# Layer 0: overlapping the next pair's q/k projection and stacking with the end of the current attention pass

A Trainium2 kernel in raw Bass, reviewed for correctness before it was run.

## The reference

~~~python
import numpy as np
import jax
import jax.numpy as jnp
def _softmax(x, axis=-1):
    return jax.nn.softmax(x, axis=axis)
def _gelu(x):
    return jax.nn.gelu(x, approximate=True)
def _silu(x):
    return jax.nn.silu(x)
def _sigmoid(x):
    return jax.nn.sigmoid(x)
def _layernorm(x, axis=-1, eps=1e-5):
    m = jnp.mean(x, axis=axis, keepdims=True)
    v = jnp.var(x, axis=axis, keepdims=True)
    return (x - m) / jnp.sqrt(v + eps)
def _scatter_add(tgt, idx, src, axis=0):
    return tgt.at[idx].add(src)
def _segment_sum(src, seg, n):
    return jax.ops.segment_sum(src, seg, n)
kernel_name = 'mk_adj_preln_d2_adj_256_a7e1ba'
def setup_inputs(seed: int = 0):
    np.random.seed(seed)
    _w = jnp.asarray
    def _rec_inputs():
        import jax
        import jax.numpy as jnp
        _gk = jax.random.key(seed)
        x = -0.0005207 + 1.001 * jax.random.normal(jax.random.fold_in(_gk, 1), (8, 2048, 256), jnp.float32)
        _w = (1.0 + jnp.arange(2048, dtype=jnp.float32)) ** -0.5
        _w = _w / _w.mean()
        _pij = jnp.clip(0.00390625 * _w[:, None] * _w[None, :], 0.0, 1.0)
        _a = jax.random.uniform(jax.random.fold_in(_gk, 2), (2048, 2048)) < _pij
        adj = _a.astype(jnp.int32)
        return x, adj
    x, adj = _rec_inputs()
    def _L0_gnn_setup():
        import jax, jax.numpy as jnp
        import numpy as np
        import math
        CHUNK = 256
        NUM_HEADS = 4
        EPS = 1e-05
        key = jax.random.key(seed)
        ks = jax.random.split(key, 12)
        B, N, F = (4, 2048, 256)
        x = jax.random.normal(ks[0], (B, N, F), dtype=jnp.float32)
        adj_matrix = jax.random.randint(ks[1], (N, N), 0, 2, dtype=jnp.int32)
        s = 1.0 / math.sqrt(F)
        Wq = jax.random.normal(ks[2], (F, F), dtype=jnp.float32) * s
        bq = jnp.zeros((F,), dtype=jnp.float32)
        Wk = jax.random.normal(ks[3], (F, F), dtype=jnp.float32) * s
        bk = jnp.zeros((F,), dtype=jnp.float32)
        Wv = jax.random.normal(ks[4], (F, F), dtype=jnp.float32) * s
        bv = jnp.zeros((F,), dtype=jnp.float32)
        Wo = jax.random.normal(ks[5], (F, F), dtype=jnp.float32) * s
        bo = jnp.zeros((F,), dtype=jnp.float32)
        gamma = jnp.ones((F,), dtype=jnp.float32)
        beta = jnp.zeros((F,), dtype=jnp.float32)
        return {'x': x, 'adj_matrix': adj_matrix, 'Wq': Wq, 'bq': bq, 'Wk': Wk, 'bk': bk, 'Wv': Wv, 'bv': bv, 'Wo': Wo, 'bo': bo, 'gamma': gamma, 'beta': beta}
    _L0_gnn_all = _L0_gnn_setup()
    _L0_gnn_in = {k: v for k, v in _L0_gnn_all.items() if k in ('Wq', 'bq', 'Wk', 'bk', 'Wv', 'bv', 'Wo', 'bo', 'gamma', 'beta', )}
    del _L0_gnn_all
    def _L1_gnn_setup():
        import jax, jax.numpy as jnp
        import numpy as np
        IN_DIM = 256
        OUT_DIM = 64
        NUM_HEADS = 4
        ALPHA = 0.2
        NEG_INF = -9000000000000000.0
        key = jax.random.key(seed)
        k1, k2, k3, k4 = jax.random.split(key, 4)
        B, N = (4, 2048)
        h = jax.random.normal(k1, (B, N, IN_DIM), dtype=jnp.float32)
        adj = jax.random.randint(k2, (N, N), 0, 2, dtype=jnp.int32)
        W = jax.random.normal(k3, (IN_DIM, NUM_HEADS * OUT_DIM), dtype=jnp.float32) * (1.0 / np.sqrt(IN_DIM))
        a = jax.random.normal(k4, (2 * OUT_DIM,), dtype=jnp.float32) * (1.0 / np.sqrt(2 * OUT_DIM))
        return {'h': h, 'adj': adj, 'W': W, 'a': a}
    _L1_gnn_all = _L1_gnn_setup()
    _L1_gnn_in = {k: v for k, v in _L1_gnn_all.items() if k in ('W', 'a', )}
    del _L1_gnn_all
    return {
        "x": x,
        "adj": adj,
        "L0_gnn_Wq": _L0_gnn_in["Wq"],
        "L0_gnn_bq": _L0_gnn_in["bq"],
        "L0_gnn_Wk": _L0_gnn_in["Wk"],
        "L0_gnn_bk": _L0_gnn_in["bk"],
        "L0_gnn_Wv": _L0_gnn_in["Wv"],
        "L0_gnn_bv": _L0_gnn_in["bv"],
        "L0_gnn_Wo": _L0_gnn_in["Wo"],
        "L0_gnn_bo": _L0_gnn_in["bo"],
        "L0_gnn_gamma": _L0_gnn_in["gamma"],
        "L0_gnn_beta": _L0_gnn_in["beta"],
        "L1_gnn_W": _L1_gnn_in["W"],
        "L1_gnn_a": _L1_gnn_in["a"],
    }
def reference(x, adj, L0_gnn_Wq, L0_gnn_bq, L0_gnn_Wk, L0_gnn_bk, L0_gnn_Wv, L0_gnn_bv, L0_gnn_Wo, L0_gnn_bo, L0_gnn_gamma, L0_gnn_beta, L1_gnn_W, L1_gnn_a):
    import jax
    import jax.numpy as jnp
    def _L0_gnn_ref(x, adj_matrix, Wq, bq, Wk, bk, Wv, bv, Wo, bo, gamma, beta):
        import jax, jax.numpy as jnp
        import numpy as np
        import math
        CHUNK = 256
        NUM_HEADS = 4
        EPS = 1e-05
        B, N, Fin = x.shape
        H = NUM_HEADS
        Dout = Wq.shape[0]
        Dh = Dout // H
        Nc = N // CHUNK
        q = (x @ Wq.T + bq).reshape(B, N, H, Dh).transpose(0, 2, 1, 3)
        k = (x @ Wk.T + bk).reshape(B, N, H, Dh).transpose(0, 2, 1, 3)
        v = (x @ Wv.T + bv).reshape(B, N, H, Dh).transpose(0, 2, 1, 3)
        kc = k.reshape(B, H, Nc, CHUNK, Dh)
        vc = v.reshape(B, H, Nc, CHUNK, Dh)
        scores = jnp.einsum('bhnd,bhjcd->bhnjc', q, kc) / jnp.sqrt(jnp.asarray(Dh, dtype=q.dtype))
        scores = jnp.clip(scores, -10.0, 10.0)
        mask = adj_matrix.reshape(N, Nc, CHUNK)[None, None]
        scores = jnp.where(mask == 0, jnp.asarray(-10.0, scores.dtype), scores)
        attn = jax.nn.softmax(scores, axis=-1)
        ctx = jnp.einsum('bhnjc,bhjcd->bhnd', attn, vc)
        ctx = ctx.transpose(0, 2, 1, 3).reshape(B, N, Dout)
        out = ctx @ Wo.T + bo
        out = out + x
        mu = jnp.mean(out, axis=-1, keepdims=True)
        var = jnp.mean(jnp.square(out - mu), axis=-1, keepdims=True)
        out = (out - mu) * jax.lax.rsqrt(var + EPS) * gamma + beta
        return out
    def _L1_gnn_ref(h, adj, W, a):
        import jax, jax.numpy as jnp
        import numpy as np
        IN_DIM = 256
        OUT_DIM = 64
        NUM_HEADS = 4
        ALPHA = 0.2
        NEG_INF = -9000000000000000.0
        B, N, _ = h.shape
        H, D = (NUM_HEADS, OUT_DIM)
        q = (h @ W).reshape(B, N, H, D)
        a_src, a_dst = (a[:D], a[D:])
        e_src = jnp.einsum('bnhd,d->bnh', q, a_src)
        e_dst = jnp.einsum('bnhd,d->bnh', q, a_dst)
        e = e_src[:, :, None, :] + e_dst[:, None, :, :]
        e = jnp.where(e >= 0, e, ALPHA * e)
        mask = (adj > 0)[None, :, :, None]
        e = jnp.where(mask, e, NEG_INF)
        attn = jax.nn.softmax(e, axis=2)
        h_prime = jnp.einsum('bijh,bjhd->bihd', attn, q)
        return jax.nn.elu(h_prime.reshape(B, N, H * D))
    h = jnp.maximum(_layernorm(x, axis=-1), 0.0)
    x = x + _L0_gnn_ref(h, adj, L0_gnn_Wq, L0_gnn_bq, L0_gnn_Wk, L0_gnn_bk, L0_gnn_Wv, L0_gnn_bv, L0_gnn_Wo, L0_gnn_bo, L0_gnn_gamma, L0_gnn_beta)
    h = jnp.maximum(_layernorm(x, axis=-1), 0.0)
    x = x + _L1_gnn_ref(h, adj, L1_gnn_W, L1_gnn_a)
    return x
_drawn_inputs = setup_inputs
def setup_inputs(seed=0):
    import zlib
    import numpy as np
    out = dict(_drawn_inputs(seed))
    spreads = {'L0_gnn_bq': (0.0, 0.8),
     'L0_gnn_bk': (0.0, 0.8),
     'L0_gnn_bv': (0.0, 0.1),
     'L0_gnn_bo': (0.0, 0.411),
     'L0_gnn_gamma': (1.0, 0.2),
     'L0_gnn_beta': (0.0, 0.1)}
    factors = {}
    for name, (base, spread) in spreads.items():
        noise = np.random.default_rng([zlib.crc32(name.encode()), seed]).standard_normal(out[name].shape)
        drawn = base * np.exp(spread * noise) if base else spread * noise
        out[name] = jnp.asarray(drawn.astype(out[name].dtype))
    for name, factor in factors.items():
        out[name] = (out[name] * factor).astype(out[name].dtype)
    return out
~~~

## The kernel before

This version passed the check below.

Parts that the change does not touch are left out, as marked.

~~~python
import math
import concourse.bass as bass
from concourse import mybir
from contextlib import ExitStack
ALU = mybir.AluOpType
ACT = mybir.ActivationFunctionType
AX_X = mybir.AxisListType.X
F32 = mybir.dt.float32
F16 = mybir.dt.float16
I32 = mybir.dt.int32
U8 = mybir.dt.uint8
RMAX = bass.bass_isa.ReduceOp.max
P = 128
IW = 512
CHUNK = 256
CLIP = 10.0
EPS = 1e-5
ALPHA = 0.2
BEHIND = 2
LAG = 2
EBUF = 8
def spread(ap, n):
    p, m = ap.shape
    return ap.rearrange("p (a m) -> p a m", a=1).broadcast_to([p, n, m])
def layer0(nc, x, adjT, wqT, bq, wkT, bk, wvT, bv, bv_cols, woT, bo, gamma, beta, near, x1):
    B, N, F = x.shape
    NT = N // P
    KT = F // P
    D = F // 4
    PAIRS = F // (2 * D)
    IB = N // IW
    NCH = N // CHUNK
    JC = CHUNK // P
    assert PAIRS == KT == 2 and 2 * D == P and JC == 2 and NT % EBUF == 0
    STAGES = 6
    NEAR = NT // 2
    LO, HI = math.exp(-CLIP), math.exp(CLIP)
    G_TR, G_V, G_QK, G_WO = KT * NT // 4, NT // 2, 2 * IB, NT // 2
    G_FIRST = G_TR + G_QK + G_V
    G_B = G_QK + G_QK + G_V
    J_B = G_WO + G_TR
    T_IB, T_PR, T_B = NT, IB * NT, PAIRS * IB * NT
    C_IB, C_PR, C_B = NCH, IB * NCH, PAIRS * IB * NCH
    CUT_FIRST, CUT_OTHER = (set(), {1, 3, 5, 7, 9, 11, 13}), {3, 7, 11}
    ADD_FIRST, ADD_OTHER = ({NCH - 1}, {NCH - 1}), set(range(NCH)) - {1, 3, 5}
    assert all(NT - 1 not in s for s in (*CUT_FIRST, CUT_OTHER))
    assert all(NCH - 1 in s for s in (*ADD_FIRST, ADD_OTHER)) and BEHIND <= JC
    def cuts_of(pr, ib):
        return CUT_FIRST[pr] if isinstance(ib, int) and ib == 0 else CUT_OTHER
    def adds_of(pr, ib):
        return ADD_FIRST[pr] if isinstance(ib, int) and ib == 0 else ADD_OTHER
    def count(b, pr, ib, first, other, upto):
        pair = [len(first[k]) + (IB - 1) * len(other) for k in range(PAIRS)]
        base = b * sum(pair) + sum(pair[:pr])
        if isinstance(ib, int) and ib == 0:
            return base + len([t for t in first[pr] if t <= upto])
        before = ib * len(other) + len([t for t in other if t <= upto])
# ... lines 58 to 65 left out
    S_K, S_Q = 8 * 16, 4 * 16
    with ExitStack() as ctx_:
        def sb(name, shape, dt):
            return ctx_.enter_context(nc.sbuf_tensor(name, shape, dt))
        def sem(name):
            return ctx_.enter_context(nc.semaphore(name))
        mask = sb("a_mask", [P, NT, N], U8)
        h = sb("a_h", [P, NT, F], F32)
        xr = sb("a_xr", [P, NT, F], F32)
        o = sb("a_o", [P, NT, F], F32)
        hT = sb("a_hT", [P, KT, N], F32)
        v = sb("a_v", [P, NT, F], F32)
        ctxT = sb("a_ctxT", [P, PAIRS, N], F32)
        q_st = sb("a_q_st", [P, 2, N], F16)
        kh_st = sb("a_kh_st", [P, 2, N], F16)
        kl_st = sb("a_kl_st", [P, 2, N], F16)
        e = sb("a_e", [P, EBUF, 2, IW], F32)
        q_hi, q_lo, k_hi, k_lo = (e[:, EBUF // 2 + i, :, :].rearrange("p a n -> p (a n)").bitcast(F16)
                                  for i in range(4))
        wq, wk = sb("a_wq", [P, KT, F], F32), sb("a_wk", [P, KT, F], F32)
        wv, wo = sb("a_wv", [P, KT, F], F32), sb("a_wo", [P, KT, F], F32)
        bq_c, bk_c = sb("a_bq", [P, PAIRS], F32), sb("a_bk", [P, PAIRS], F32)
        bv_r, bo_r = sb("a_bv", [P, F], F32), sb("a_bo", [P, F], F32)
        gamma_r, beta_r = sb("a_gamma", [P, F], F32), sb("a_beta", [P, F], F32)
        both = sb("a_both", [P, 2, 2, IW], F32)
        h_sum = sb("a_h_sum", [P, KT, NCH], F32)
        v_sum = sb("a_v_sum", [P, PAIRS, NCH], F32)
        bv_c, bv_lo = sb("a_bv_c", [P, PAIRS], F32), sb("a_bv_lo", [P, PAIRS], F32)
        consts = sb("a_consts", [P, 3], F32)
        minus_lo, lo_sum, half_neg = (consts[:, i:i + 1] for i in range(3))
        part = sb("a_part", [P, IW], F32)
# ... lines 97 to 103 left out
        sc = ctx_.enter_context(nc.psum_tensor("a_sc", [P, 4, IW], F32))
        num = ctx_.enter_context(nc.psum_tensor("a_num", [P, 2, IW], F32))
        den = ctx_.enter_context(nc.psum_tensor("a_den", [P, IW], F32))
        pj = ctx_.enter_context(nc.psum_tensor("a_pj", [P, IW], F32))
# ... lines 108 to 119 left out
        rstd_ready = sem("a_rstd_ready")
        shift_ready = sem("a_shift_ready")
        kept = sem("a_kept")
        h_ready = sem("a_h_ready")
        o_ready = sem("a_o_ready")
        bias_added = sem("a_bias_added")
        group_ready = sem("a_group_ready")
        group_free = sem("a_group_free")
        behind_ready = sem("a_behind_ready")
        behind_free = sem("a_behind_free")
        hi_ready = sem("a_hi_ready")
        k_stacked, q_stacked = sem("a_k_stacked"), sem("a_q_stacked")
        q_begun = sem("a_q_begun")
        scores_ready = sem("a_scores_ready")
        exp_ready = sem("a_exp_ready")
        cut = sem("a_cut")
        cut_here = sem("a_cut_here")
        p_ready = sem("a_p_ready")
        both_ready = sem("a_both_ready")
        den_made = sem("a_den_made")
        h_summed = sem("a_h_summed")
        v_sum_ready = sem("a_v_sum_ready")
        v_sum_made = sem("a_v_sum_made")
        bv_scaled = sem("a_bv_scaled")
        p_used = sem("a_p_used")
        ln_ready = sem("a_ln_ready")
        inverse_ready = sem("a_inverse_ready")
        chunk_free = sem("a_chunk_free")
        ctx_added = sem("a_ctx_added")
        ctx_done = sem("a_ctx_done")
        post_step = sem("a_post_step")
        out_ready = sem("a_out_ready")
        block = ctx_.enter_context(nc.Block())
        def stage(t):
            k, half = (t % STAGES) // 2, t % 2
            if k == 0:
                return e[:, 2 * half:2 * half + 2, :, :].rearrange("p a b n -> p (a b n)").bitcast(I32)
            if k == 1:
                return ctxT[:, half, :].bitcast(I32)
            return o[:, half * NT // 2:(half + 1) * NT // 2, :].rearrange("p t f -> p (t f)").bitcast(I32)
        def near_tile(t):
            return v[:, (t % NEAR) * 2:(t % NEAR) * 2 + 2, :].rearrange("p a f -> p (a f)").bitcast(U8)[:, 0:N]
        def rows_of(dram, b):
            return dram[bass.ds(b, 1), :, :].rearrange("a (t p) f -> p (a t) f", p=P)
        def g_qk1(b):
            return b * G_B + G_FIRST
        def g_qk_next(b):
            return b * G_B + G_FIRST + G_QK
        def g_v_next(b):
            return b * G_B + G_FIRST + G_QK + G_QK
        def j_wo(b):
            return b * J_B - G_WO
# ... lines 172 to 174 left out
        def _(sp):
            sp.dma_start(h[:], rows_of(x, 0)).then_inc(x_in, 16)
            for w, src in ((wq, wqT), (wk, wkT), (wv, wvT), (wo, woT)):
                sp.dma_start(w[:], src.rearrange("(k p) n -> p k n", p=P)).then_inc(weights_in, 16)
            for c, src in ((bq_c, bq), (bk_c, bk), (bv_c, bv_cols)):
                sp.dma_start(c[:], src).then_inc(weights_in, 16)
            for r, src in ((bv_r, bv), (bo_r, bo), (gamma_r, gamma), (beta_r, beta)):
                sp.dma_start(r[:], src.rearrange("(a n) -> a n", a=1).broadcast_to([P, F])).then_inc(weights_in, 16)
            def store_near(t):
                sp.wait_ge(mask_built, 2 * (t + 1))
                sp.dma_start(near[t * P:(t + 1) * P, :], near_tile(t)).then_inc(near_stored[t % NEAR], 16)
            for t in range(NT):
                if t >= STAGES:
                    store_near(t - STAGES)
                sp.dma_start(stage(t), adjT[t * P:(t + 1) * P, :]).then_inc(adj_in[t % STAGES], 16)
            for t in range(NT - STAGES, NT):
                store_near(t)
            def stack(g):
                sp.wait_ge(group_free, g + 4 + IB)
                for hd in range(2):
                    mine = slice(hd * D, (hd + 1) * D)
                    for dst, src in ((kh_st, k_hi), (kl_st, k_lo)):
                        sp.dma_start(dst[0:D, hd, :], src[mine, :]).then_inc(k_stacked, 16)
                        sp.dma_start(dst[D:P, hd, :], src[mine, :]).then_inc(k_stacked, 16)
                for cols, free, done in ((slice(0, IW), IB + 1, q_begun), (slice(IW, N), 2 * IB, q_stacked)):
                    sp.wait_ge(group_free, g + 4 + free)
                    for hd in range(2):
                        mine = slice(hd * D, (hd + 1) * D)
                        sp.dma_start(q_st[0:D, hd, cols], q_hi[mine, cols]).then_inc(done, 16)
                        sp.dma_start(q_st[D:P, hd, cols], q_lo[mine, cols]).then_inc(done, 16)
            def store(b):
                sp.wait_ge(out_ready, b + 1)
                sp.sem_inc(waited, 1)
                sp.dma_start(rows_of(x1, b), o[:]).then_inc(x1_stored, 16)
            def batch(b, first, nxt):
                if nxt:
                    if first:
                        sp.wait_ge(group_free, G_TR + 4)
                    else:
                        sp.wait_ge(behind_free, j_wo(b) + 1)
                        sp.sem_inc(waited, 1)
                    sp.dma_start(h[:], rows_of(x, b + 1)).then_inc(x_in, 16)
                if not first:
                    store(b - 1)
                sp.dma_start(xr[:], rows_of(x, b)).then_inc(xr_in, 16)
                stack(g_qk1(b))
                if nxt:
                    stack(g_qk_next(b))
            sp.sem_inc(x1_stored, 16)
            stack(G_TR)
# ... lines 225 to 259 left out
            batch(B - 1, False, False)
            make_rstd(2 * B - 1, rstd_o)
        @block.scalar
        def _(act):
            nc.scalar.preload_act_table_set("natural_log_exp_and_others")
            act.sem_inc(ln_ready, 1)
            def make_h(t):
                nc.scalar.activation(h[:, t, :], h[:, t, :], ACT.Relu, bias=shift_x[:, t:t + 1],
                                     scale=rstd_x[:, t:t + 1]).then_inc(h_ready, 1)
            def make_o(t):
                nc.scalar.activation(o[:, t, :], xr[:, t, :], ACT.Relu, bias=shift_r[:, t:t + 1],
                                     scale=rstd_r[:, t:t + 1]).then_inc(o_ready, 1)
            def high_halves(first, pr):
                for g in range(G_QK):
                    to, bias = ((k_hi, bk_c), (q_hi, bq_c))[g // IB]
                    act.wait_ge(group_ready, first + g + 1)
                    nc.scalar.activation(to[:, (g % IB) * IW:(g % IB + 1) * IW], sc[:, g % 4, :], ACT.Identity,
                                         bias=bias[:, pr:pr + 1]).then_inc(hi_ready, 1)
            def invert(done):
                act.wait_ge(den_made, done + 3)
                act.wait_ge(ctx_added, done + 1)
                nc.scalar.activation(part[:], den[:], ACT.Ln, bias=lo_sum).then_inc(ln_ready, 1)
                act.wait_ge(ln_ready, done + 2)
                nc.scalar.activation(part[:], part[:], ACT.Exp, scale=-1.0).then_inc(inverse_ready, 1)
            def cut_low(at, jt):
                slot = e[:, jt % EBUF, :, :]
                act.wait_ge(exp_ready, at + 1)
                nc.scalar.activation(slot, slot, ACT.Relu, bias=minus_lo).then_inc(cut, 1)
            def scale_v_sums(b):
                act.wait_ge(v_sum_ready, b + 1)
                for pr in range(PAIRS):
                    last = nc.scalar.activation(v_sum[:, pr, :], den[:, pr * NCH:(pr + 1) * NCH], ACT.Identity,
                                                bias=bv_lo[:, pr:pr + 1], scale=LO)
                last.then_inc(v_sum_made, 1)
            def attend(b, pr, nxt):
                t0, c0 = b * T_B + pr * T_PR, b * C_B + pr * C_PR
                def block_of(ib, first):
                    for jt in range(NT):
                        at = t0 + ib * T_IB + jt
                        act.wait_ge(scores_ready, at + 1)
                        act.wait_ge(p_used, at + (2 if jt % JC == 0 else 1))
                        if first and jt == EBUF // 2:
                            act.wait_ge(q_stacked, (b * PAIRS + pr + 1) * S_Q)
                        nc.scalar.activation(e[:, jt % EBUF, :, :], sc[:, 2 * (jt % 2):2 * (jt % 2) + 2, :],
                                             ACT.Exp, scale=float(D) ** -0.5).then_inc(exp_ready, 1)
                        if not (first and jt == 0) and jt - 1 not in cuts_of(pr, ib):
                            cut_low(at - 1, (jt - 1) % NT)
                        if first and pr == 1:
                            if nxt:
                                make_h(jt)
                            make_o(jt)
                        if jt % JC == 0 and not (first and jt < LAG * JC):
                            invert(c0 + ib * C_IB + jt // JC - LAG)
                if pr == 1:
                    act.wait_ge(xr_in, 16 * b + 16)
                    act.wait_ge(kept, b + 1)
                    if nxt:
                        act.wait_ge(shift_ready, b + 2)
                block_of(0, True)
                with act.Fori(1, IB) as ib:
                    block_of(ib, False)
                cut_low(t0 + T_PR - 1, NT - 1)
                for c in range(LAG):
                    invert(c0 + C_PR - LAG + c)
            def batch(b, nxt):
                attend(b, 0, nxt)
                act.wait_ge(p_used, EBUF + b * T_B + T_PR)
                high_halves(g_qk1(b), 1)
                act.wait_ge(x1_stored, 16 * b + 16)
                attend(b, 1, nxt)
                if nxt:
                    act.wait_ge(p_used, EBUF + b * T_B + T_B)
                    high_halves(g_qk_next(b), 0)
                    scale_v_sums(b + 1)
            act.wait_ge(shift_ready, 1)
            for t in range(NT):
                make_h(t)
            act.wait_ge(weights_in, 176)
            high_halves(G_TR, 0)
            act.wait_ge(const_ready, 4)
            act.wait_ge(bv_scaled, 1)
            scale_v_sums(0)
            act.wait_ge(mask_built, 2 * NT)
            with act.Fori(0, B - 1) as b:
                batch(b, True)
            batch(B - 1, False)
        @block.vector
        def _(dve):
            dve.sem_inc(group_free, 4)
            dve.sem_inc(chunk_free, 2)
            dve.sem_inc(ctx_added, 1)
            dve.sem_inc(behind_free, 1)
            def stats_of(src, t):
                nc.vector.bn_stats(stats[:, t, :], src[:, t, :]).then_inc(stats_made, 1)
            def aggregate(k):
                dve.wait_ge(stats_made, (k + 1) * NT)
# ... lines 356 to 366 left out
            def move_hT(g):
                dve.wait_ge(group_ready, g + 1)
                nc.vector.tensor_copy(hT[:, g % KT, (g // KT) * IW:(g // KT + 1) * IW],
                                      sc[:, g % 4, :]).then_inc(group_free, 1)
            def low_half(first, g, pr, halves):
                hi, lo, bias = ((k_hi, k_lo, bk_c), (q_hi, q_lo, bq_c))[g // IB]
                cols = slice((g % IB) * IW, (g % IB + 1) * IW)
                dve.wait_ge(hi_ready, halves + g + 1)
                nc.vector.scalar_tensor_tensor(lo[:, cols], sc[:, g % 4, :], bias[:, pr:pr + 1],
                                               hi[:, cols], ALU.add, ALU.subtract).then_inc(group_free, 1)
            def move_v(first, g):
                dve.wait_ge(group_ready, first + g + 1)
                nc.vector.tensor_tensor(v[:, 2 * g:2 * g + 2, :], sc[:, g % 4, :].rearrange("p (a f) -> p a f", a=2),
                                        spread(bv_r[:], 2), ALU.add).then_inc(group_free, 1)
            def sum_h():
                nc.vector.reduce_sum(h_sum[:], hT[:].rearrange("p k (c n) -> p k c n", c=NCH),
                                     axis=AX_X).then_inc(h_summed, 1)
            def weigh(b, pr, at, ib, jt):
                slot = e[:, jt % EBUF, :, :]
                if jt in cuts_of(pr, ib):
                    dve.wait_ge(exp_ready, at + 1)
# ... lines 388 to 391 left out
                nc.vector.scalar_tensor_tensor(slot, slot, HI - LO, spread(mask[:, jt, bass.ds(ib * IW, IW)], 2),
                                               ALU.min, ALU.mult).then_inc(p_ready, 1)
            def add_tiles(at, done, jt):
                dve.wait_ge(p_ready, at + 1)
                dve.wait_ge(den_made, done + 1)
                nc.vector.tensor_tensor(both[:, (jt // JC) % 2, :, :], e[:, (jt - 1) % EBUF, :, :], e[:, jt % EBUF, :, :],
                                        ALU.add).then_inc(both_ready, 1)
            def normalise(done, pr, c, cols, fresh):
                dve.wait_ge(p_used, EBUF + JC * (done + 1))
                dve.wait_ge(inverse_ready, done + 1)
                nc.vector.scalar_tensor_tensor(part[:], num[:, c % 2, :], v_sum[:, pr, c:c + 1],
                                               part[:], ALU.add, ALU.mult).then_inc(chunk_free, 1)
                dve.wait_ge(chunk_free, done + 3)
                if fresh:
                    nc.vector.tensor_copy(cols, part[:]).then_inc(ctx_added, 1)
                else:
                    nc.vector.tensor_tensor(cols, cols, part[:], ALU.add).then_inc(ctx_added, 1)
            def add_context(b, g, j):
                dve.wait_ge(behind_ready, j + 1)
# ... lines 411 to 427 left out
            def attend(b, pr, first_b, nxt):
                t0, c0 = b * T_B + pr * T_PR, b * C_B + pr * C_PR
                end_last = pr == 0 and not first_b
                def block_of(ib, first, last):
                    for jt in range(NT):
                        if jt % JC == 0 and not (first and jt < LAG * JC):
                            c = jt // JC - LAG
                            cols = ctxT[:, pr, bass.ds((ib if c >= 0 else ib - 1) * IW, IW)]
                            normalise(c0 + ib * C_IB + c, pr, c % NCH, cols, c == 0)
                        weigh(b, pr, t0 + ib * T_IB + jt, ib, jt)
                        if jt % JC == JC - 1 and jt // JC in adds_of(pr, ib):
                            add_tiles(t0 + ib * T_IB + jt, c0 + ib * C_IB + jt // JC, jt)
                        if first and end_last:
                            if jt == 0:
                                dve.wait_ge(bias_added, 2 * b)
# ... lines 443 to 450 left out
                            if jt >= G_WO + 2:
                                for t in range(3 * (jt - G_WO - 2), min(3 * (jt - G_WO - 1), NT)):
                                    centre(t)
                        if last and end_last and jt < NT // 2:
                            if jt == 0:
                                dve.wait_ge(rstd_ready, 2 * b + 1)
                            finish(b - 1, 2 * jt)
                            done = finish(b - 1, 2 * jt + 1)
                            if jt == NT // 2 - 1:
                                done.then_inc(out_ready, 1)
                        if last and pr == 0 and nxt and jt >= NT // 2:
                            if jt == NT // 2:
                                dve.wait_ge(x_in, 16 * b + 32)
                            stats_of(h, 2 * jt - NT)
                            stats_of(h, 2 * jt - NT + 1)
                        if last and pr == 1 and nxt and jt < G_TR:
                            move_hT_group(jt, j_tr(b, first_b) + jt)
                block_of(0, True, False)
                with dve.Fori(1, IB - 1) as ib:
                    block_of(ib, False, False)
                block_of(IB - 1, False, True)
                if pr == 0 and nxt:
                    aggregate(2 * b + 1)
                for c in range(NCH - LAG, NCH):
                    normalise(c0 + C_PR - NCH + c, pr, c, ctxT[:, pr, N - IW:N], False)
                if pr == 0 and nxt:
                    make_shift(2 * b + 1)
            def batch(b, first, nxt):
                dve.wait_ge(v_sum_made, b + 1)
                attend(b, 0, first, nxt)
                for g in range(G_QK):
                    low_half(g_qk1(b), g, 1, (2 * b + 1) * G_QK)
                attend(b, 1, first, nxt)
                nc.vector.drain().then_inc(ctx_done, 1)
                if nxt:
                    keep()
                    for g in range(G_QK):
                        low_half(g_qk_next(b), g, 0, (2 * b + 2) * G_QK)
                    dve.wait_ge(behind_free, j_wo(b + 1) + 1)
                    sum_h()
                    for g in range(G_V):
                        move_v(g_v_next(b), g)
                else:
                    dve.wait_ge(bias_added, 2 * b + 2)
                    for g in range(G_WO):
                        add_context(b, g, j_wo(b + 1) - G_TR + g)
                        stats_of_o(g, j_wo(b + 1) - G_TR + g)
                    aggregate(2 * b + 1)
                    dve.wait_ge(mv_ready, 2 * b + 2)
# ... lines 500 to 512 left out
            for t in range(NT):
# ... lines 514 to 521 left out
                if t == 2 + G_TR // 2:
                    dve.wait_ge(weights_in, 176)
                    nc.vector.tensor_scalar(bv_lo[:], bv_c[:], CHUNK * LO, None, ALU.mult).then_inc(bv_scaled, 1)
                    dve.wait_ge(group_free, G_TR + 4)
                    sum_h()
                if t >= NT - G_QK:
                    low_half(G_TR, t - (NT - G_QK), 0, 0)
            for k in range(NEAR):
                dve.wait_ge(near_stored[k], 32)
            for g in range(G_V):
                move_v(G_TR + G_QK, g)
            batch(0, True, True)
            with dve.Fori(1, B - 1) as b:
# ... lines 535 to 537 left out
        def _(pe):
# ... lines 539 to 541 left out
            def group(g):
                pe.wait_ge(group_free, g + 1)
            def transpose_h(first, tiles):
                for g in range(G_TR):
# ... lines 546 to 551 left out
                    last.then_inc(group_ready, 1)
            def project_qk(first, pr, groups):
                for g in groups:
                    group(first + g)
# ... lines 556 to 570 left out
            def project_context(g, j):
                pe.wait_ge(behind_free, j + 1)
                for k in range(2):
                    t = 2 * g + k
                    for pr in range(PAIRS):
                        last = nc.tensor.matmul(pj[:, k * F:(k + 1) * F], ctxT[:, pr, t * P:(t + 1) * P],
                                                wo[:, pr, :], start=(pr == 0), stop=(pr == PAIRS - 1))
                last.then_inc(behind_ready, 1)
            def transpose_next(g, j):
# ... lines 580 to 584 left out
            def score(ib, jt):
                rows = slice(jt * P, (jt + 1) * P)
                for hd in range(2):
                    out = sc[:, 2 * (jt % 2) + hd, :]
                    q = q_st[:, hd, bass.ds(ib * IW, IW)]
                    nc.tensor.matmul(out, kh_st[:, hd, rows], q, start=True, stop=False)
                    last = nc.tensor.matmul(out, kl_st[:, hd, rows], q, start=False, stop=True)
                last.then_inc(scores_ready, 1)
            def sum_v(b):
                pe.wait_ge(h_summed, b + 1)
                for pr in range(PAIRS):
                    for kt in range(KT):
                        last = nc.tensor.matmul(den[:, pr * NCH:(pr + 1) * NCH], wv[:, kt, pr * P:(pr + 1) * P],
                                                h_sum[:, kt, :], start=(kt == 0), stop=(kt == KT - 1))
                last.then_inc(v_sum_ready, 1)
            def apply(at, done, jt, pr, inc):
                c = (jt // JC) % 2
                if jt % JC == 0:
                    pe.wait_ge(chunk_free, done + 1)
                pe.wait_ge(p_ready, at + 1)
                for hd in range(2):
                    last = nc.tensor.matmul(num[hd * D:(hd + 1) * D, c, :],
                                            v[:, jt, pr * P + hd * D:pr * P + (hd + 1) * D],
                                            e[:, jt % EBUF, hd, :], start=(jt % JC == 0), stop=(jt % JC == JC - 1))
                if inc:
                    last.then_inc(p_used, inc)
            def sum_added(done, c, added):
                pe.wait_ge(both_ready, added)
                pe.wait_ge(ln_ready, done + 1)
                for hd in range(2):
                    last = nc.tensor.matmul(den[hd * D:(hd + 1) * D, :], ones[:], both[:, c % 2, hd, :],
                                            start=True, stop=True)
                last.then_inc(den_made, 1)
            def sum_tiles(at, done, jt):
                pe.wait_ge(p_ready, at + 1)
                pe.wait_ge(ln_ready, done + 1)
                for k in range(JC):
                    for hd in range(2):
                        last = nc.tensor.matmul(den[hd * D:(hd + 1) * D, :], ones[:],
                                                e[:, (jt - 1 + k) % EBUF, hd, :], start=(k == 0), stop=(k == JC - 1))
                last.then_inc(den_made, 1)
            def attend(b, pr, first_b, nxt, free_at):
                t0, c0 = b * T_B + pr * T_PR, b * C_B + pr * C_PR
                pe.wait_ge(k_stacked, (b * PAIRS + pr + 1) * S_K)
                pe.wait_ge(q_begun, (b * PAIRS + pr + 1) * S_Q)
                for k in range(2):
                    pe.wait_ge(group_free, free_at + 2 * k - 2)
                    score(0, k)
                if pr == 0:
                    pe.wait_ge(v_sum_made, b + 1)
                def follow(ib, jt):
                    at, chunk = t0 + ib * T_IB + jt, c0 + ib * C_IB + jt // JC
                    c = (jt // JC) % NCH
                    added = jt < 0 or c in adds_of(pr, ib)
                    if jt % JC == JC - 1:
                        if added:
                            sum_added(chunk, c, adds(b, pr, ib, jt // JC))
                        else:
                            sum_tiles(at, chunk, jt % NT)
                    apply(at, chunk, jt % NT, pr, 1 if added else (2 if jt % JC == JC - 1 else 0))
                def block_of(ib, first, last):
                    for jt in range(NT):
                        if jt + 2 < NT or not last:
                            pe.wait_ge(exp_ready, t0 + ib * T_IB + jt + 1)
                            if jt + 2 == NT:
                                pe.wait_ge(q_stacked, (b * PAIRS + pr + 1) * S_Q)
                            score(ib + (jt + 2) // NT, (jt + 2) % NT)
                        elif pr == 0 or nxt:
                            pe.wait_ge(exp_ready, t0 + ib * T_IB + jt + 1)
                            if pr and jt + 2 == NT:
                                pe.wait_ge(behind_free, j_wo(b + 1) + 1)
                            k = 2 * (jt + 2 - NT)
                            project_qk((g_qk1, g_qk_next)[pr](b), 1 - pr, (k, k + 1))
                        if not (first and jt < BEHIND):
                            follow(ib, jt - BEHIND)
                        if first and pr == 0 and not first_b and jt < G_WO:
                            project_context(jt, j_wo(b) + jt)
                        if last and pr == 1 and nxt and jt < G_TR:
                            if jt == 0:
                                pe.wait_ge(h_ready, (b + 2) * NT)
                            transpose_next(jt, j_tr(b, first_b) + jt)
                block_of(0, True, False)
                with pe.Fori(1, IB - 1) as ib:
                    block_of(ib, False, False)
                block_of(IB - 1, False, True)
                for k in range(BEHIND):
                    follow(IB, k - BEHIND)
            def batch(b, first, nxt):
                attend(b, 0, first, nxt, g_qk1(b) + 4)
                project_qk(g_qk1(b), 1, range(IB, G_QK))
                attend(b, 1, first, nxt, g_qk1(b) + G_QK + 4)
                if nxt:
                    project_qk(g_qk_next(b), 0, range(IB, G_QK))
                    project_v(g_v_next(b))
                    sum_v(b + 1)
# ... lines 680 to 684 left out
            pe.wait_ge(weights_in, 176)
            pe.wait_ge(group_free, G_TR + 4)
            project_qk(G_TR, 0, range(G_QK))
            project_v(G_TR + G_QK)
            sum_v(0)
            batch(0, True, True)
# ... lines 691 to 693 left out
def layer1(nc, x1, near, w, a, s_dram, out):
    B, N, F = x1.shape
    NT, KT, D = N // P, F // P, F // 4
    HEADS = F // D
    HW = 2 * IW
    FX = F + 2 * HEADS
    NH = KT * N // HW
    TB = NH * NT
    PB = 4
    TK = IW // P
    G_TR, G_PJ = KT * NT // 4, NT
    G_PREP = G_TR + G_PJ + 2
    G_END = 3
    M_IN = 4
    ROWS, MEAN = G_PREP - 2, G_PREP - 1
# ... lines 709 to 720 left out
    with ExitStack() as ctx_:
        def sb(name, shape, dt):
            return ctx_.enter_context(nc.sbuf_tensor(name, shape, dt))
        def sem(name):
            return ctx_.enter_context(nc.semaphore(name))
# ... lines 726 to 759 left out
        num = ctx_.enter_context(nc.psum_tensor("b_num", [P, 2, 2, IW], F32))
        den = ctx_.enter_context(nc.psum_tensor("b_den", [P, 2, IW], F32))
        pj = ctx_.enter_context(nc.psum_tensor("b_pj", [P, 2, IW], F32))
# ... lines 763 to 907 left out
        def _(act):
# ... lines 909 to 940 left out
            def copy_sums(b, n):
                act.wait_ge(p_used, PB + (b * NH + n + 1) * NT)
                nc.scalar.activation(den_s[:, n % 2, :], den[:, n % 2, :], ACT.Copy).then_inc(sums_copied, 1)
                nc.scalar.activation(num_s[:, n % 2, :, :], num[:, n % 2, :, :], ACT.Copy).then_inc(sums_copied, 1)
# ... lines 945 to 983 left out
        def _(dve):
# ... lines 985 to 1013 left out
            def weigh(b, n, jt):
                dve.wait_ge(p_used, b * TB + n * NT + jt + 1)
                cols = slice((n % 2) * HW, (n % 2 + 1) * HW)
                for k in range(2):
# ... lines 1018 to 1129 left out
        def _(pe):
# ... lines 1131 to 1164 left out
            def batch(b, first, nxt):
# ... lines 1166 to 1172 left out
                for n in range(NH):
# ... lines 1174 to 1179 left out
                    for jt in range(NT):
# ... lines 1181 to 1187 left out
                        for ib in range(2):
                            for k in range(2):
                                c = 2 * k + ib
                                last = nc.tensor.matmul(den[c * 32:(c + 1) * 32, s, :], g32[:, jt, 2 * pr + k, :],
                                                        p[:, jt % PB, k, ib * IW:(ib + 1) * IW],
                                                        start=(jt == 0), stop=end)
                        last.then_inc(p_used, 1)
                        for g_ in behind[n * NT + jt]:
                            if g_ not in at:
                                continue
                            pe.wait_ge(*frees[done])
                            done += 1
                            if g_[0] == "prep":
# ... lines 1201 to 1236 left out
def kernel(**inputs):
# ... lines 1238 to 1243 left out
    def put(name, a):
        a = _np.ascontiguousarray(a)
        arrays[name] = a
        return nc.dram_tensor(name, a.shape, _mybir.dt.from_np(a.dtype), kind="ExternalInput").ap()
    x = _np.asarray(inputs["x"])
    B, N, F = x.shape
# ... lines 1250 to 1257 left out
    x1 = nc.dram_tensor("x1", (B, N, F), f32, kind="Internal").ap()
    near = nc.dram_tensor("near", (N, N), _mybir.dt.uint8, kind="Internal").ap()
    s_rows = nc.dram_tensor("s_rows", (4 * N // P, P), f32, kind="Internal").ap()
    out = nc.dram_tensor("out", (B, N, F), f32, kind="ExternalOutput").ap()
# ... lines 1262 to 1266 left out
~~~

## The change

The change shortens the gap between two attention passes of layer 0. The fp16 halves of k and q move to score slots 2 to 5, which the last block frees earlier. ScalarE and VectorE can then split the k groups between the last two chunk normalisations instead of after them. Stacking of k is divided into two column halves with a new semaphore `k_begun`, so the next pass starts scoring once half of k and the first 512 columns of q have landed.

~~~diff
--- before.py
+++ after.py
@@ -79,10 +79,9 @@
         q_st = sb("a_q_st", [P, 2, N], F16)
         kh_st = sb("a_kh_st", [P, 2, N], F16)
         kl_st = sb("a_kl_st", [P, 2, N], F16)
         e = sb("a_e", [P, EBUF, 2, IW], F32)
-        q_hi, q_lo, k_hi, k_lo = (e[:, EBUF // 2 + i, :, :].rearrange("p a n -> p (a n)").bitcast(F16)
-                                  for i in range(4))
+        k_hi, k_lo, q_hi, q_lo = (e[:, i, :, :].rearrange("p a n -> p (a n)").bitcast(F16) for i in range(2, 6))
         wq, wk = sb("a_wq", [P, KT, F], F32), sb("a_wk", [P, KT, F], F32)
         wv, wo = sb("a_wv", [P, KT, F], F32), sb("a_wo", [P, KT, F], F32)
         bq_c, bk_c = sb("a_bq", [P, PAIRS], F32), sb("a_bk", [P, PAIRS], F32)
         bv_r, bo_r = sb("a_bv", [P, F], F32), sb("a_bo", [P, F], F32)
@@ -128,9 +127,9 @@
         behind_ready = sem("a_behind_ready")
         behind_free = sem("a_behind_free")
         hi_ready = sem("a_hi_ready")
         k_stacked, q_stacked = sem("a_k_stacked"), sem("a_q_stacked")
-        q_begun = sem("a_q_begun")
+        k_begun, q_begun = sem("a_k_begun"), sem("a_q_begun")
         scores_ready = sem("a_scores_ready")
         exp_ready = sem("a_exp_ready")
         cut = sem("a_cut")
         cut_here = sem("a_cut_here")
@@ -152,9 +151,9 @@
         block = ctx_.enter_context(nc.Block())
         def stage(t):
             k, half = (t % STAGES) // 2, t % 2
             if k == 0:
-                return e[:, 2 * half:2 * half + 2, :, :].rearrange("p a b n -> p (a b n)").bitcast(I32)
+                return e[:, 6 * half:6 * half + 2, :, :].rearrange("p a b n -> p (a b n)").bitcast(I32)
             if k == 1:
                 return ctxT[:, half, :].bitcast(I32)
             return o[:, half * NT // 2:(half + 1) * NT // 2, :].rearrange("p t f -> p (t f)").bitcast(I32)
         def near_tile(t):
@@ -189,20 +188,25 @@
                 sp.dma_start(stage(t), adjT[t * P:(t + 1) * P, :]).then_inc(adj_in[t % STAGES], 16)
             for t in range(NT - STAGES, NT):
                 store_near(t)
             def stack(g):
-                sp.wait_ge(group_free, g + 4 + IB)
-                for hd in range(2):
-                    mine = slice(hd * D, (hd + 1) * D)
-                    for dst, src in ((kh_st, k_hi), (kl_st, k_lo)):
-                        sp.dma_start(dst[0:D, hd, :], src[mine, :]).then_inc(k_stacked, 16)
-                        sp.dma_start(dst[D:P, hd, :], src[mine, :]).then_inc(k_stacked, 16)
-                for cols, free, done in ((slice(0, IW), IB + 1, q_begun), (slice(IW, N), 2 * IB, q_stacked)):
-                    sp.wait_ge(group_free, g + 4 + free)
+                def stack_k(cols, groups, done):
+                    sp.wait_ge(group_free, g + 4 + groups)
+                    for hd in range(2):
+                        mine = slice(hd * D, (hd + 1) * D)
+                        for dst, src in ((kh_st, k_hi), (kl_st, k_lo)):
+                            sp.dma_start(dst[0:D, hd, cols], src[mine, cols]).then_inc(done, 16)
+                            sp.dma_start(dst[D:P, hd, cols], src[mine, cols]).then_inc(done, 16)
+                def stack_q(cols, groups, done):
+                    sp.wait_ge(group_free, g + 4 + IB + groups)
                     for hd in range(2):
                         mine = slice(hd * D, (hd + 1) * D)
                         sp.dma_start(q_st[0:D, hd, cols], q_hi[mine, cols]).then_inc(done, 16)
                         sp.dma_start(q_st[D:P, hd, cols], q_lo[mine, cols]).then_inc(done, 16)
+                stack_k(slice(0, N // 2), IB // 2, k_begun)
+                stack_q(slice(0, IW), 1, q_begun)
+                stack_k(slice(N // 2, N), IB, k_stacked)
+                stack_q(slice(IW, N), IB, q_stacked)
             def store(b):
                 sp.wait_ge(out_ready, b + 1)
                 sp.sem_inc(waited, 1)
                 sp.dma_start(rows_of(x1, b), o[:]).then_inc(x1_stored, 16)
@@ -268,10 +272,10 @@
                                      scale=rstd_x[:, t:t + 1]).then_inc(h_ready, 1)
             def make_o(t):
                 nc.scalar.activation(o[:, t, :], xr[:, t, :], ACT.Relu, bias=shift_r[:, t:t + 1],
                                      scale=rstd_r[:, t:t + 1]).then_inc(o_ready, 1)
-            def high_halves(first, pr):
-                for g in range(G_QK):
+            def high_halves(first, pr, groups):
+                for g in groups:
                     to, bias = ((k_hi, bk_c), (q_hi, bq_c))[g // IB]
                     act.wait_ge(group_ready, first + g + 1)
                     nc.scalar.activation(to[:, (g % IB) * IW:(g % IB + 1) * IW], sc[:, g % 4, :], ACT.Identity,
                                          bias=bias[:, pr:pr + 1]).then_inc(hi_ready, 1)
@@ -318,25 +322,28 @@
                 block_of(0, True)
                 with act.Fori(1, IB) as ib:
                     block_of(ib, False)
                 cut_low(t0 + T_PR - 1, NT - 1)
+                first, target = (g_qk1, g_qk_next)[pr](b), 1 - pr
+                if pr == 0 or nxt:
+                    act.wait_ge(p_used, EBUF + t0 + T_PR - 2 * JC)
                 for c in range(LAG):
+                    if pr == 0 or nxt:
+                        high_halves(first, target, (2 * c, 2 * c + 1))
                     invert(c0 + C_PR - LAG + c)
+                if pr == 0 or nxt:
+                    high_halves(first, target, range(2 * LAG, G_QK))
             def batch(b, nxt):
                 attend(b, 0, nxt)
-                act.wait_ge(p_used, EBUF + b * T_B + T_PR)
-                high_halves(g_qk1(b), 1)
                 act.wait_ge(x1_stored, 16 * b + 16)
                 attend(b, 1, nxt)
                 if nxt:
-                    act.wait_ge(p_used, EBUF + b * T_B + T_B)
-                    high_halves(g_qk_next(b), 0)
                     scale_v_sums(b + 1)
             act.wait_ge(shift_ready, 1)
             for t in range(NT):
                 make_h(t)
             act.wait_ge(weights_in, 176)
-            high_halves(G_TR, 0)
+            high_halves(G_TR, 0, range(G_QK))
             act.wait_ge(const_ready, 4)
             act.wait_ge(bv_scaled, 1)
             scale_v_sums(0)
             act.wait_ge(mask_built, 2 * NT)
@@ -470,22 +477,26 @@
                     block_of(ib, False, False)
                 block_of(IB - 1, False, True)
                 if pr == 0 and nxt:
                     aggregate(2 * b + 1)
-                for c in range(NCH - LAG, NCH):
+                for k in range(LAG):
+                    if pr == 0 or nxt:
+                        for g in (2 * k, 2 * k + 1):
+                            low_half((g_qk1, g_qk_next)[pr](b), g, 1 - pr, (2 * b + 1 + pr) * G_QK)
+                    c = NCH - LAG + k
                     normalise(c0 + C_PR - NCH + c, pr, c, ctxT[:, pr, N - IW:N], False)
                 if pr == 0 and nxt:
                     make_shift(2 * b + 1)
             def batch(b, first, nxt):
                 dve.wait_ge(v_sum_made, b + 1)
                 attend(b, 0, first, nxt)
-                for g in range(G_QK):
+                for g in range(2 * LAG, G_QK):
                     low_half(g_qk1(b), g, 1, (2 * b + 1) * G_QK)
                 attend(b, 1, first, nxt)
                 nc.vector.drain().then_inc(ctx_done, 1)
                 if nxt:
                     keep()
-                    for g in range(G_QK):
+                    for g in range(2 * LAG, G_QK):
                         low_half(g_qk_next(b), g, 0, (2 * b + 2) * G_QK)
                     dve.wait_ge(behind_free, j_wo(b + 1) + 1)
                     sum_h()
                     for g in range(G_V):
@@ -624,9 +635,9 @@
                                                 e[:, (jt - 1 + k) % EBUF, hd, :], start=(k == 0), stop=(k == JC - 1))
                 last.then_inc(den_made, 1)
             def attend(b, pr, first_b, nxt, free_at):
                 t0, c0 = b * T_B + pr * T_PR, b * C_B + pr * C_PR
-                pe.wait_ge(k_stacked, (b * PAIRS + pr + 1) * S_K)
+                pe.wait_ge(k_begun, (b * PAIRS + pr + 1) * S_K)
                 pe.wait_ge(q_begun, (b * PAIRS + pr + 1) * S_Q)
                 for k in range(2):
                     pe.wait_ge(group_free, free_at + 2 * k - 2)
                     score(0, k)
@@ -645,8 +656,10 @@
                 def block_of(ib, first, last):
                     for jt in range(NT):
                         if jt + 2 < NT or not last:
                             pe.wait_ge(exp_ready, t0 + ib * T_IB + jt + 1)
+                            if first and jt + 2 == NT // 2:
+                                pe.wait_ge(k_stacked, (b * PAIRS + pr + 1) * S_K)
                             if jt + 2 == NT:
                                 pe.wait_ge(q_stacked, (b * PAIRS + pr + 1) * S_Q)
                             score(ib + (jt + 2) // NT, (jt + 2) % NT)
                         elif pr == 0 or nxt:
~~~

## The check

The check is the build for the chip, then a run in the instruction-level simulator with its race detector on. The run must end, and the outputs must be finite and agree with the reference within bounds. The ways it can end:

A. it passes
B. a data race: two accesses to the same memory (SBUF, PSUM or DRAM) that nothing orders, a PSUM bank conflict among them
C. a semaphore race: a wait that different increments can meet, or an increment or clear that is not ordered with a wait and can change what the wait sees
D. deadlock or hang: instructions wait on each other for ever, whether the build finds the cycle, the simulator stops, or the run times out
E. NaN or inf turns up in an output or on the way
F. wrong values: finite, but they differ from the reference by more than the check allows
G. a read of memory that was never written or still holds another tile's data, or an access out of bounds
H. the build refuses the kernel: no space, an operand or instruction that the hardware rules do not allow, or a check of the builder such as low-precision accumulation
I. the chip stops the program with an error

## The review, before the run

Sizes: NT = 16, EBUF = 8, JC = 2, NCH = 8, IB = 4, G_QK = 8, LAG = 2. One `e` slot is 4 KiB per partition, exactly one fp16 `[P, 2048]` half. After the change k_hi, k_lo, q_hi and q_lo occupy slots 2, 3, 4 and 5.

**Setup staging: safe.** `e[:, 6 * half:6 * half + 2]` gives slots 0–1 and 6–7, disjoint from 2–5. The first pass's exps wait for `mask_built`.

**Writing k into slots 2 and 3 at the end of a pass: safe.** In the last block these slots hold tiles 10 and 11, chunk 5, which is not in `ADD_OTHER`. PE therefore reads them in `sum_tiles` and `apply`, and the increment of 2 comes on tile 11. ScalarE waits for `EBUF + t0 + T_PR - 2 * JC`, which is exactly tiles 0–11 used. VectorE's k_lo write follows through `hi_ready`.

**Writing q into slots 4 and 5: safe.** These hold tiles 12 and 13. `range(2 * LAG, G_QK)` comes after `invert(C_PR - 1)`, which waits for the last chunk's `den_made`. PE has applied tiles 12 and 13 by then. VectorE's `add_tiles` read of chunk 6 is ordered through `both_ready`.

**PSUM: safe.** PE writes sc banks 0–1 and 2–3 only after `exp_ready` of tiles 14 and 15. For each group, ScalarE's read precedes VectorE's through `hi_ready`, and `group_free` precedes PE's reuse.

**Deadlock: none found.**
- ScalarE runs hi 0,1; invert 6; hi 2,3; invert 7; hi 4–7.
- VectorE runs lo 0,1; normalise 6; lo 2,3; normalise 7; lo 4–7.
- Invert 7 needs `ctx_added` from normalise 6, which needs lo 0,1, invert 6 and PE's apply of tile 13.
- PE issues groups 0–3 at jt 14 and 15 and needs no new low half for them.
- SP's thresholds are g+6, g+9, g+8 and g+12. Each is reachable, and the third is already met when SP arrives.

**Counts: they match.** Each `stack_k` issues 2·2·2 = 8 DMAs (128 = S_K) and each `stack_q` issues 4 (64 = S_Q). `halves` is (2b+1+pr)·8, as before. PE consumes every total before the next stack can start.

**Overwriting `kh_st`/`kl_st`: safe.** The previous pass's last score (tile 15, issued at jt 13) precedes group 0 on PE, so it precedes the group_free that SP waits for. The second half is read first by score(0, 8), guarded by `if first and jt + 2 == NT // 2`.

**Releasing the k source slots: this deserves the least trust.** The second-half DMAs read `src[mine, cols]` with cols 1024–2047 of k_hi and k_lo. Those bytes are `e[:, 2, 1, :]` and `e[:, 3, 1, :]`. The new pass's exps write whole slots, slot 2 at jt = 2 and slot 3 at jt = 3. Before those writes ScalarE waits for:
- `scores_ready`. Of the stacking semaphores, PE waited only for `k_begun` and `q_begun` before scores 2 and 3, and its `k_stacked` wait comes at jt = 6.
- `p_used`, which concerns tiles 10 and 11 of the previous pass.
- `q_stacked`, but only at `jt == EBUF // 2`, which is jt = 4 and two tiles too late for slot 2.

No other wait covers it. `group_free` shows that the source was written, not that a DMA has read it. `q_begun` belongs to DMAs issued before the second k half, so queue order gives nothing either.

The old layout was sound. It had q in slots 4–5 behind the jt = 4 wait, and k in 6–7 behind PE's full `k_stacked` wait before the first score. Now k's source sits below the jt = 4 wait, and PE's initial wait covers half of k.

The window is real. Eight 128 KiB copies use 64 partitions each. By the Trainium skill's SBUF page, 64 partitions reach only half of the DMA ports, about 218 GB/s, so the copies take around 5 µs. The third exp starts only a few microseconds after `q_begun`. Even when the DMA finishes first, ScalarE's write and the DMA's read have no semaphore path between them. A happens-before detector should report this at the first pass.

Numerics are unchanged, and no new unwritten read appears.

Chances: A 9%, B 83%, C 2%, D 2%, E 0.5%, F 2%, G 0.5%, H 0.5%, I 0.5%.

Forecast: B.

## The result

The version failed with a data race.

~~~text
RaceCondition: Single-core race (core 0)
WRITE(a_e) without proper synchronization with prior op READ(a_e) that updates a_k_stacked to 32, but this WRITE only waited on a_k_stacked >= 0. The prior op is SDMA packets on HWDGE queue of SP (qSPDynamicHW) engines 0,1,2,3,4,5,6,7,8,9,10,11,12,13,14,15 (#57 on engine 0).
Prior Instruction I-129 :  SP DMACopy out=[dt.float16@a_kh_st_set+263168:[[4096, 64], [1, 1024]]] in=[dt.float16@a_e_set+5120:[[16384, 64], [1, 1024]]] queue=qSPDynamicHW mode=Copy oob_is_err=True cce_op=AluOpType.bypass single_packet=False ant_dge_precooked=False  update:S[a_k_stacked]+=16
Current Instruction I-485 : ACT Activation wait:S[a_p_used]>=R[Activation_tmp_482] out=[dt.float32@a_e_set+2048:[[8192, 128], [1, 1024]]] in=[dt.float32@a_sc_set:[[2048, 128], [1, 1024]], 0, 0.125, 0] func=ActivationFunctionType.Exp  update:S[a_exp_ready]++1
~~~

## The repair

A later version passed the same check. Against the failing version:

~~~diff
--- before.py
+++ after.py
@@ -296,18 +296,20 @@
                                                 bias=bv_lo[:, pr:pr + 1], scale=LO)
                 last.then_inc(v_sum_made, 1)
             def attend(b, pr, nxt):
                 t0, c0 = b * T_B + pr * T_PR, b * C_B + pr * C_PR
                 def block_of(ib, first):
                     for jt in range(NT):
                         at = t0 + ib * T_IB + jt
                         act.wait_ge(scores_ready, at + 1)
                         act.wait_ge(p_used, at + (2 if jt % JC == 0 else 1))
+                        if first and jt == 2:
+                            act.wait_ge(k_stacked, (b * PAIRS + pr + 1) * S_K)
                         if first and jt == EBUF // 2:
                             act.wait_ge(q_stacked, (b * PAIRS + pr + 1) * S_Q)
                         nc.scalar.activation(e[:, jt % EBUF, :, :], sc[:, 2 * (jt % 2):2 * (jt % 2) + 2, :],
                                              ACT.Exp, scale=float(D) ** -0.5).then_inc(exp_ready, 1)
                         if not (first and jt == 0) and jt - 1 not in cuts_of(pr, ib):
                             cut_low(at - 1, (jt - 1) % NT)
                         if first and pr == 1:
                             if nxt:
                                 make_h(jt)
~~~

## Why

**Fault.** The change moves the k halves to low slots. In `k_hi, k_lo, q_hi, q_lo = (e[:, i, :, :]... for i in range(2, 6))`, k_hi is slot 2 and k_lo is slot 3. It also splits the stacking of k. Columns 0–1023 signal `k_begun`. Columns 1024–2047, issued by `stack_k(slice(N // 2, N), IB, k_stacked)`, signal `k_stacked`. PE now starts a pass after `pe.wait_ge(k_begun, ...)` and takes `k_stacked` only at `if first and jt + 2 == NT // 2`, which is jt = 6.

PE's new wait protects the destination, `kh_st`/`kl_st`. Nothing protects the source, and exps overwrite slots 2 and 3 at jt = 2 and jt = 3.

**Decoding the message.**
- The read starts at fp16 element 5120 of `a_e`. A slot is 2048 fp16, so 5120 = 2·2048 + 1024: slot 2, columns from 1024, the second half of k_hi. The pattern covers 64 partitions and 1024 columns.
- The destination offset is 263168 = 64·4096 + 1024, which is `kh_st[64:128, 0, 1024:2048]`. That is the second DMA of the second-half `stack_k`, head 0, hence `k_stacked` to 32. A cumulative value of 32 belongs to the first stack, `stack(G_TR)`.
- The write starts at fp32 element 2048 with 1024 elements: all of slot 2, written by an `Exp`. It covers the bytes being read.
- An `Exp` of the first pass writes slot 2 at jt = 2, and next at jt = 10. Tile 10's score comes after PE's `k_stacked` wait, so the racing exp is jt = 2 of batch 0, pair 0.

**Why nothing orders them.** In ScalarE's code order, exp 2 has behind it waits on `scores_ready` and `p_used`. PE's score for tile 2 waited for `k_begun`, `q_begun` and earlier exps. The `q_stacked` wait stands at `jt == EBUF // 2`, which is 4. The detector therefore reports that the write "only waited on a_k_stacked >= 0".

**Why the old version passed.** k lay in slots 6 and 7, and PE waited for the whole of `k_stacked` before its first score. Every exp inherited that wait through `scores_ready`. q lay in slots 4 and 5, behind ScalarE's own wait at jt = 4.

**Repair.** The added lines are `if first and jt == 2:` and `act.wait_ge(k_stacked, (b * PAIRS + pr + 1) * S_K)`. Each stack's second half makes 2·2·2 = 8 DMAs of 16, which is 128 = S_K, so the full total means that all eight have finished with k_hi and k_lo.

ScalarE's program order extends the wait from jt = 2 to slot 3 at jt = 3. `block_of(0, True)` runs once per pass, so every pair and batch is covered. The first-half reads were already ordered: `k_begun`, then PE's score, then `scores_ready`.

This is a cure, since the producer of the overwrite now waits for the reader's completion. It adds no cycle: inside `stack` SP waits only for `group_free`, and the increments it needs do not depend on the new pass's exps.

The shown repair has no other lines. The new slots, the early `high_halves`/`low_half` groups and both `stack_k` halves stay as they were and passed, so they are not at fault in themselves.

**Not settled.** The report names one conflicting pair. The reads by the other seven second-half copies, those of k_lo in slot 3 among them, follow from the code, not from the message. No run shows whether values would have gone wrong in the simulator's timing, or what the new wait costs in time.

## On a chip

It can do harm: if the exp lands before a copy has read its source, the bytes of fp32 exponentials go into `kh_st` or `kl_st` as fp16 keys, and tiles among 8–15 of that pass can be scored wrongly. This rests on the code and on the Trainium skill's DMA page, by which a completion semaphore is what a kernel author has to order against a DMA; whether the timing would lose the race on a chip is not run.

## The review in hindsight

The review was right in letter, place and mechanism. The deciding step was to ask who releases the source of the second-half copies, not only who reads their destination: "`group_free` shows that the source was written, not that a DMA has read it." It also listed the waits around exps 2 and 3 and found that "PE's initial wait covers half of k". The tool named the same slot and the same semaphore.

Two supporting remarks were not tested or derived. Calling the `q_stacked` wait "two tiles too late for slot 2" is right about the trips, but it may suggest that an earlier `q_stacked` wait would do, and no run tried that. That semaphore counts the q copies, which SP issues after the second k half; the repair waits on `k_stacked` itself. "The third exp starts only a few microseconds after `q_begun`" was not derived. The forecast did not need it, because the missing semaphore path suffices.

## What to carry to other kernels

When one wait is split into an early half and a late half, list everything the old wait ordered: readers of the copy's destination, and also later writers of its source. Each later compute writer of bytes that the late half's SP copies read must be ordered after that half, by a wait of its own or one it inherits through another engine, before its first overwrite. When staging data moves to other slots of a rotating buffer, recompute the trip at which each slot is first overwritten and compare it with the trip at which the releasing wait stands.
